# A change to a kernel

A Trainium2 kernel in raw Bass. Each change is traced through the code before it is run; then its result is given, and at the end why.

## The inputs

The reference program's inputs, by name, type and shape:

~~~text
x: float32 [3125, 128]
src: int32 [100000]
dst: int32 [100000]
edge_attr_16: float32 [100000, 16]
edge_attr_6: float32 [100000, 6]
L0_gnn_W: float32 [128, 128]
L0_gnn_a: float32 [4, 80]
L1_gnn_W_neigh: float32 [128, 128]
L1_gnn_b_neigh: float32 [128]
L1_gnn_W_self: float32 [128, 128]
L1_gnn_b_self: float32 [128]
L2_gnn_Wg: float32 [128, 128]
L2_gnn_Ws: float32 [128, 128]
L2_gnn_bg: float32 [128]
L2_gnn_W1: float32 [128, 512]
L2_gnn_b1: float32 [512]
L2_gnn_W2: float32 [512, 512]
L2_gnn_b2: float32 [512]
L2_gnn_W3: float32 [512, 128]
L2_gnn_b3: float32 [128]
L3_gnn_W: float32 [128, 128]
L3_gnn_b: float32 [128]
L3_gnn_We: float32 [6, 128]
L3_gnn_be: float32 [128]
~~~

## The kernel

This version passes the check below. Parts that the changes do not touch are left out, as marked.

~~~python
import concourse.bass as bass
from concourse import mybir
from contextlib import ExitStack
FP32 = mybir.dt.float32
BF16 = mybir.dt.bfloat16
FP16 = mybir.dt.float16
I32 = mybir.dt.int32
ALU = mybir.AluOpType
ACT = mybir.ActivationFunctionType
AX = mybir.AxisListType.X
ds = bass.ds
N = 3125
E = 100000
F = 128
# ... lines 15 to 18 left out
TS = 96
NT = -(-N // TS)
LAST = N - TS * (NT - 1)
NPAD = NT * TS
EP, EC = 125, 800
# ... lines 24 to 36 stand in the diff
E6C = 3 * EF3
OCOL = TS + E6C
HCOL = 64
FAR = 20000.0
# ... lines 41 to 47 left out
class Steps:
    def __init__(self, eng, sem):
        self.eng, self.sem, self.n, self.at = eng, sem, 0, 0
    def done(self, ins):
        ins.then_inc(self.sem, 1)
        self.n += 1
    def wait(self):
        self.eng.wait_ge(self.sem, self.at + self.n)
    def __call__(self, ins):
        self.done(ins)
        self.wait()
def gnn_stack(nc, x, src, dst, ea16, ea6, W0, a0, Wn, bn, Wsf, bs, Wg, Ws, bg, W1, b1, W2, b2, W3, b3, W4, b4, We, be, out):
    ctx = ExitStack()
    with ctx:
        def sb(name, shape, dt=FP32):
            return ctx.enter_context(nc.sbuf_tensor(name, shape, dt))
        def sem(name):
            return ctx.enter_context(nc.semaphore(name))
# ... lines 66 to 68 left out
        records = dram("records", [CH * NC, W])
        counts = dram("counts", [NT, TS, DW], FP16)
        arenaA = sb("arenaA", [128, NC * W])
        arenaB = sb("arenaB", [128, EC * W])
        arenaC = sb("arenaC", [128, 6 * EC + 500])
        ident = sb("ident", [128, 128])
        identb = sb("identb", [128, 128], BF16)
        ones = sb("ones", [128, 128])
# ... lines 77 to 85 stand in the diff
        xT, esum = arenaD[:, 0:NPAD], arenaD[:, NPAD:2 * NPAD]
        w0s = sb("w0s", [F, F])
        w0T = sb("w0T", [F, F])
        ablk = sb("ablk", [F, 2 * HEADS])
        edgeblk = sb("edgeblk", [128, 8 * HEADS])
        wcat = sb("wcat", [F, F + 2 * HEADS])
        wnT = sb("wnT", [F, F])
        wsT = sb("wsT", [F, F])
        wgs = sb("wgs", [F, 2, F])
        w4s = sb("w4s", [F, F])
        wext = sb("wext", [128, F])
        brow1 = sb("brow1", [2, F])
        brow3 = sb("brow3", [1, F])
# ... lines 99 to 107 stand in the diff
        smalls = sb("smalls", [128, 2, 48])
        ea16s = arenaA[0:EP, 0:EC * EF0]
        rec = arenaB[0:EP, :].rearrange("p (c w) -> p c w", w=W)
# ... lines 111 to 118 stand in the diff
        HE = EC // 2 * EF3
        ysflat = ys[:, :, :].rearrange("p t f -> p (t f)")
        e6h = [ysflat[0:EP, 0:HE], esum[0:EP, 0:HE]]
# ... lines 122 to 138 stand in the diff
        zerow = arenaC[:, 6 * EC - BANK:6 * EC]
        lut = arenaD[0:TS, 2 * NPAD - NC * 6:2 * NPAD].bitcast(BF16).rearrange("p (c h) -> p c h", h=12)
        o = 0
        stat = arenaC[:, o:o + UN * GR * 64].bitcast(BF16).rearrange("p (s f) -> p s f", f=128); o += UN * GR * 64
        statf = arenaC[:, o:o + UN * GR * TS].rearrange("p (s f) -> p s f", f=TS); o += UN * GR * TS
# ... lines 144 to 158 left out
        BW = BT * TS
# ... lines 160 to 163 left out
        acc = [ctx.enter_context(nc.psum_tensor(f"acc{b}", [128, BANK], FP32)) for b in range(8)]
        psT = acc[7][0:TS, 0:256].bitcast(BF16).rearrange("p (j e) -> p j e", j=GR)
        psS = acc[7][:, 256:256 + GR * HEADS * 3]
        ld_ends, ld_x, ld_e16, ld_e6, ld_w, ld_w2, ld_w3 = (
            sem(n) for n in ("ld_ends", "ld_x", "ld_e16", "ld_e6", "ld_w", "ld_w2", "ld_w3"))
        pool_step, pool_passed, consts, sent_done, e6_split = (sem(n) for n in ("pool_step", "pool_passed", "consts", "sent_done", "e6_split"))
        prep_in, prep_out = sem("prep_in"), sem("prep_out")
# ... lines 171 to 185 stand in the diff
        xh_ready, halves_ready, xT_in, xT_ready = (sem(n) for n in ("xh_ready", "halves_ready", "xT_in", "xT_ready"))
        tile_used, neigh_out, deg_in, deg_out = (sem(n) for n in ("tile_used", "neigh_out", "deg_in", "deg_out"))
        blk_ready, blk_used, out_done = sem("blk_ready"), sem("blk_used"), sem("out_done")
        mlp_in, mlp_out = sem("mlp_in"), sem("mlp_out")
        TURNS = NG // UN
        block = ctx.enter_context(nc.Block())
        @block.sync
        def _(sp):
            for lo, hi in ((0, 112), (112, EP)):
                sp.dma_start(srci[lo:hi, :], src.rearrange("(p c) -> p c", p=EP)[lo:hi, :]).then_inc(ld_ends, 16)
                sp.dma_start(dsti[lo:hi, :], dst.rearrange("(p c) -> p c", p=EP)[lo:hi, :]).then_inc(ld_ends, 16)
            sp.wait_ge(consts, 1)
            sp.dma_start(xs[0:TS, 0:NT - 1, :], x[0:TS * (NT - 1), :].rearrange("(t p) f -> p t f", p=TS)).then_inc(ld_x, 16)
            sp.dma_start(xs[0:LAST, NT - 1, :], x[TS * (NT - 1):N, :]).then_inc(ld_x, 16)
            sp.dma_start(w0s[:, :], W0).then_inc(ld_w, 16)
# ... lines 201 to 204 left out
            for j in range(8):
                sp.dma_start(edgeblk[EF0 * j:EF0 * j + EF0, HEADS * j:HEADS * j + HEADS],
                             a0[:, 2 * HF:2 * HF + EF0].rearrange("h d -> d h"), allow_slow_non_contiguous=True).then_inc(ld_w, 16)
            for lo, hi in ((0, 112), (112, EP)):
                sp.dma_start(ea16s[lo:hi, :], ea16.rearrange("(p c) d -> p (c d)", p=EP)[lo:hi, :]).then_inc(ld_e16, 16)
# ... lines 210 to 218 stand in the diff
                            (brow1[1:2, :], bs.rearrange("(a f) -> a f", a=1)),
                            (brow3[0:1, :], b3.rearrange("(a f) -> a f", a=1)),
                            (bcol[:, 0:1], bg.rearrange("(p a) -> p a", a=1)),
# ... lines 222 to 227 left out
                sp.dma_start(to, frm, allow_slow_non_contiguous=True).then_inc(ld_w2, 16)
            for k in range(TP):
                sp.wait_ge(piece_ready, k + 1)
                sp.dma_start(table[k * TT * TS:(k + 1) * TT * TS, :].rearrange("(t p) f -> p t f", p=TS),
                             tpiece).then_inc(piece_done, 16)
# ... lines 233 to 245 stand in the diff
                sp.dma_start(to, frm).then_inc(ld_w3, 16)
            for lay in range(3):
                if lay:
                    sp.wait_ge(tile_used, NT * lay)
                sp.dma_start(ring0, counts[0, :, :]).then_inc(count_in[AR], 16)
                for s in range(AR):
                    sp.dma_start(ring[:, s, :], counts[1 + s, :, :]).then_inc(count_in[s], 16)
                with sp.Fori(1, (NT - 1) // AR) as i:
                    for s in range(AR):
                        sp.wait_ge(tile_used, i * AR + (NT * lay + 2 + s - AR))
                        sp.dma_start(ring[:, s, :],
                                     counts[ds(i * AR + (1 + s), 1), :, :].rearrange("t p d -> p (t d)")).then_inc(count_in[s], 16)
            sp.wait_ge(x_ready, 4)
            sp.dma_start(out[0:TS * (NT - 1), :].rearrange("(t p) f -> p t f", p=TS), xs[0:TS, 0:NT - 1, :]).then_inc(out_done, 16)
            sp.dma_start(out[TS * (NT - 1):N, :], xs[0:LAST, NT - 1, :]).then_inc(out_done, 16)
            sp.wait_ge(out_done, 32)
        @block.gpsimd
        def _(pool):
# ... lines 264 to 270 left out
            nc.gpsimd.memset(zerob[:, :], 0.0).then_inc(consts, 1)
            step.done(nc.gpsimd.memset(ones[:, :], 1.0))
            step.done(nc.gpsimd.memset(ident[:, :], 0.0))
            step.done(nc.gpsimd.memset(degsel[:, :], 0.0))
            step(nc.gpsimd.memset(tril[:, :], 1.0))
            step.done(nc.gpsimd.affine_select(out=tril[:, :], in_=tril[:, :], compare_op=ALU.is_gt, fill=0.0,
# ... lines 277 to 288 stand in the diff
            pool.sem_inc(consts, 1)
            pool.wait_ge(ld_e6, 64)
            for k in range(2):
                e = e6h[k].rearrange("p (c d) -> p c d", d=EF3)
                to = recb[:, k * (EC // 2):(k + 1) * (EC // 2), :]
                for part in range(3):
                    at = 2 * R_E6 + EF3 * part
# ... lines 296 to 311 stand in the diff
                    pool.sem_inc(pool_passed, 1)
                    for s in range(HALF):
# ... lines 314 to 325 stand in the diff
                c0 = i * SLOTS + k * GR
                step(nc.gpsimd.tensor_copy(
                    rowid[:, k * GR:(k + 1) * GR],
                    recs[:, ds(c0, GR), R_DST:R_DST + 1].rearrange("p c w -> p (c w)").bitcast(I32)))
                pool.sem_inc(pool_passed, 1)
# ... lines 331 to 336 left out
            with pool.Fori(1, TURNS) as i:
                step.at = i * UN - UN
                for k in range(UN):
                    pool.wait_ge(msg_ready, i * UN + (k + 1 - UN))
                    gather(i, k)
        @block.tensor
        def _(pe):
            pe.wait_ge(consts, 2)
            pe.wait_ge(ld_w, 16 * (1 + 2 * HEADS + 8))
            nc.tensor.transpose(acc[0][:, 0:F], w0s[:, :], ident[:, :]).then_inc(prep_in, 1)
# ... lines 347 to 349 left out
            nc.tensor.transpose(acc[2][:, 0:F], wnT[:, :], ident[:, :]).then_inc(prep_in, 1)
            nc.tensor.transpose(acc[3][:, 0:F], wsT[:, :], ident[:, :]).then_inc(prep_in, 1)
            pe.wait_ge(prep_out, 4)
            pe.wait_ge(ld_x, 32)
            def turn_x(q, first):
                if q == 8:
                    pe.wait_ge(xT_ready, first + 1)
# ... lines 357 to 362 left out
            for t in range(NT):
                if t >= 4:
                    pe.wait_ge(prep_out, 4 + t - 3)
# ... lines 366 to 373 stand in the diff
                    last = nc.tensor.transpose(acc[5][:, k * EP:(k + 1) * EP], ein[:, k * 128:(k + 1) * 128], ident[0:EP, 0:EP])
                last.then_inc(eT_in, 1)
                pe.wait_ge(eT_out, i + 1)
                for k in range(4):
                    last = nc.tensor.matmul(acc[6][0:EP, k * 32:(k + 1) * 32], eT[:, k * EP:(k + 1) * EP], edgeblk[:, :],
# ... lines 379 to 382 left out
            pe.wait_ge(lut_in, 1)
# ... lines 384 to 386 left out
            last.then_inc(lut_pe, 1)
            pe.wait_ge(lut_act, 1)
            for k in range(24):
                if k >= 4:
                    pe.wait_ge(lut_act, k - 2)
                nc.tensor.matmul(acc[k % 4][0:TS, 0:NC // 2], s3T[:, k // 2, :], inTile[:, (k % 2) * (NC // 2):(k % 2 + 1) * (NC // 2)],
                                 start=True, stop=True).then_inc(lut_pe, 1)
            pe.wait_ge(lut_act, 25)
            pe.wait_ge(el_out, EC // 32)
            pe.wait_ge(prep_out, 4 + NT)
            pe.wait_ge(offs_read, 1)
            pe.wait_ge(zero_ready, 1)
            for b in range(7):
                last = nc.tensor.matmul(acc[b][:, :], zerob[:, :], zerow[:, :].bitcast(BF16)[:, 0:BANK], start=True, stop=False, skip_group_check=True)
            def turn_stat(i, k):
                pe.wait_ge(stat_ready, i * UN + k + 1)
                if not (isinstance(i, int) and i * UN + k == 0):
                    pe.wait_ge(looked, i * UN + k)
                for j in range(GR):
                    last = nc.tensor.transpose(psT[:, j, :], stat[:, (k % UN) * GR + j, 0:TS], identb[:, :])
                last.then_inc(turned, 1)
            def look_up(i, k):
                pe.wait_ge(dT_ready, i * UN + k + 1)
                for j in range(GR):
                    c = (i * UN + k) * GR + j
# ... lines 412 to 439 stand in the diff
            turn(0)
            with pe.Fori(1, TURNS - 1) as i:
                turn(i)
            turn(TURNS - 1, last=True)
            for lay in range(3):
# ... lines 445 to 458 left out
                def count_tile(k, tile, start):
                    for h, half in enumerate((xh, xl)):
                        for b, (at, n) in enumerate(DB):
                            last = nc.tensor.matmul(acc[b][:, 0:n], half[:, ds(k, 1), :].rearrange("p t f -> p (t f)"),
                                                    tile[:, at:at + n], start=start and h == 0, stop=False,
                                                    skip_group_check=True)
# ... lines 465 to 472 left out
                for q in range(NB):
                    tiles = range(q * BT, min(NT, q * BT + BT))
                    n = len(tiles) * TS
                    cols = slice(q * BW, q * BW + n)
                    if lay == 1:
                        at = 9 * q
# ... lines 479 to 515 left out
        def _(act):
# ... lines 517 to 524 left out
            def copy_xT(first):
                for q in range(NB):
                    n = min(NPAD - q * BW, BW)
                    act.wait_ge(xT_in, first + q + 1)
                    nc.scalar.copy(xT[:, q * BW:q * BW + n], acc[q % 8][:, 0:n]).then_inc(xT_ready, 1)
            copy_xT(0)
            for t in range(NT):
# ... lines 532 to 537 left out
                nc.scalar.copy(ssrc[:, t, :], acc[t % 4][0:TS, TW:TW + HEADS]).then_inc(prep_out, 1)
            act.wait_ge(ld_e16, 32)
            def edge_logits(i):
                nc.scalar.copy(ein[:, :], ea16s[:, ds(i * 512, 512)]).then_inc(ein_ready, 1)
                act.wait_ge(eT_in, i + 1)
                nc.scalar.copy(eT[:, :], acc[5][:, 0:4 * EP]).then_inc(eT_out, 1)
                act.wait_ge(el_in, i + 1)
                nc.scalar.copy(rec[:, ds(i * 32, 32), R_EA:R_EA + HEADS],
                               acc[6][0:EP, 0:128].rearrange("p (c h) -> p c h", h=HEADS)).then_inc(el_out, 1)
# ... lines 547 to 551 left out
            def copy_stat(i, k):
                act.wait_ge(turned, i * UN + k + 1)
                s = (k % UN) * GR
                nc.scalar.copy(dT[:, s:s + GR, :], psT[:, :, :]).then_inc(dT_ready, 1)
# ... lines 556 to 584 stand in the diff
                        copy_stat(i, k + 2)
# ... lines 586 to 606 stand in the diff
            turn(0)
            with act.Fori(1, TURNS - 1) as i:
                turn(i)
            turn(TURNS - 1, last=True)
            act.wait_ge(main_done, NC)
# ... lines 612 to 616 left out
            for lay in range(4):
# ... lines 618 to 625 left out
                if lay != 1:
                    act.wait_ge(tile_used, NT * (lay + 1))
                    for b, (at, n) in enumerate(DB):
                        nc.scalar.mul(neT[:, at:at + n], acc[b][:, 0:n], 1.0 / XS).then_inc(neigh_out, 1)
                else:
                    for q in range(NB):
                        n = min(NPAD - q * BW, BW)
                        at = 9 * q
                        act.wait_ge(mlp_in, at + 1)
                        nc.scalar.activation(h0[:, 0:n], acc[7][:, 0:n], ACT.Relu, bias=bcol[:, 0:1]).then_inc(mlp_out, 1)
                        for m in range(KH):
                            act.wait_ge(mlp_in, at + 2 + m)
                            nc.scalar.activation(h1[:, m, 0:n], acc[m][:, 0:n], ACT.Tanh, bias=bcol[:, 1 + m:2 + m]).then_inc(mlp_out, 1)
                        for m in range(KH):
                            act.wait_ge(mlp_in, at + 6 + m)
                            nc.scalar.activation(h2[:, m, 0:n], acc[4 + m][:, 0:n], ACT.Tanh, bias=bcol[:, 1 + KH + m:2 + KH + m]).then_inc(mlp_out, 1)
        @block.vector
        def _(dve):
            step = Steps(dve, dve_step)
# ... lines 645 to 687 stand in the diff
                if part < 2:
                    step(V.tensor_tensor(ssrc[:, :, :], ssrc[:, :, :], s3[:, :, :, part], ALU.subtract))
            step(V.memset(mf[0:1, 0, :], 0.0))
# ... lines 691 to 713 stand in the diff
            dve.wait_ge(maps_ready, 1)
            dve.wait_ge(consts, 3)
            dve.wait_ge(recs_in, 16)
            V.memset(zerow[:, :], 0.0).then_inc(zero_ready, 1)
            def stat_group(i, k):
# ... lines 719 to 728 stand in the diff
                z = smalls[:, k % 2, 0:16]
                z3 = z.rearrange("p (j h) -> p j h", h=HEADS)
                dve.wait_ge(src_logits, i * UN + k + 1)
                V.tensor_reduce(z, psS[:, :].rearrange("p (a b) -> p a b", b=3), AX, ALU.add).then_inc(looked, 1)
# ... lines 733 to 741 left out
                V.tensor_tensor(z3, z3, m.rearrange("p (j a) -> p j a", a=1).to_broadcast([128, GR, HEADS]), ALU.subtract).then_inc(shifted, 1)
            def messages(i, k):
# ... lines 744 to 751 left out
                if not (isinstance(i, int) and i * UN + k < 2):
                    dve.wait_ge(main_done, (i * UN + k) * GR - GR)
# ... lines 754 to 757 left out
            def one_hot(i, k, j):
                c = (i * UN + k) * GR + j
                if not (isinstance(i, int) and c < GR):
                    dve.wait_ge(main_done, c - (GR - 1))
                V.tensor_scalar(hot[j], iotad[:, :], recs[:, ds(c, 1), R_DC:R_DC + 1].rearrange("p c w -> p (c w)"),
                                None, ALU.is_equal).then_inc(hot_ready, 1)
# ... lines 764 to 781 left out
            before = step.n
            with dve.Fori(1, TURNS - 1) as i:
                step.at = i * PER_TURN - PER_TURN
                turn(i)
                assert step.n == before + PER_TURN
# ... lines 787 to 793 stand in the diff
            V.tensor_scalar(scr, yr, 0.0, None, ALU.min).then_inc(elu_in, 1)
            dve.wait_ge(elu_in, 1)
            step(V.scalar_tensor_tensor(yr, yr, 0.0, xr, ALU.max, ALU.add))
            dve.wait_ge(elu_exp, 1)
            step(V.scalar_tensor_tensor(yr, scr, -1.0, yr, ALU.add, ALU.add))
            def wide(v):
                return v.rearrange("p (t a) -> p t a", a=1).to_broadcast([TS, NT, F])
            def norm():
# ... lines 802 to 806 left out
                V.tensor_scalar(st[0:TS, 0, :], st[0:TS, 0, :], 1.0 / F, EPS, ALU.mult, ALU.add).then_inc(root_in, 1)
            for lay in range(4):
# ... lines 809 to 811 left out
                V.tensor_tensor(xr, xr, wide(st[0:TS, 2, :]), ALU.mult).then_inc(x_ready, 1)
# ... lines 813 to 816 left out
                V.scalar_tensor_tensor(xl, xr, XS, xh, ALU.mult, ALU.subtract).then_inc(halves_ready, 1)
# ... lines 818 to 858 left out
~~~

## The check

Each version is built for the chip and then run in the instruction-level simulator with its race detector on. The run must end, and the outputs must be finite and agree with the reference within bounds. A version can fail by a data race, a semaphore race, a deadlock, NaN or inf, wrong values, a read of memory that it has not written, or a refusal by the build. The simulator fills memory that was never written with NaN and refuses most reads of bytes that still belong to an earlier tile.

## Change 1, to the kernel above

~~~diff
--- before.py
+++ after.py
@@ -24,13 +24,17 @@
 CH = 128
 GR = 4
 UN = 4
-NC = -(-(E // CH + NT) // (GR * UN)) * GR * UN
+NBIN = 2 * NT
+NC = -(-(E // CH + NBIN) // (GR * UN)) * GR * UN
 NG = NC // GR
 SLOTS = GR * UN
 BANK = 512
 DW = 3136
 DB = [(b * BANK, min(BANK, DW - b * BANK)) for b in range(-(-DW // BANK))]
-CEN = 1562
+HB = 3
+LOW = HB * BANK
+HW_ = DW - LOW
+BLOCKS = [64, 96, 160, 240, 240]
 W = 16
 R_DST, R_DC, R_SL, R_EA, R_E6 = 0, 1, 2, 3, 7
 TW = F + HEADS
@@ -77,9 +81,9 @@
         zerob = sb("zerob", [128, 128], BF16)
         tril = sb("tril", [128, 128])
         degsel = sb("degsel", [128, F])
-        iotad = sb("iotad", [128, DW], FP16)
+        iotad = sb("iotad", [128, HW_], FP16)
         iotas = sb("iotas", [128, TS], BF16)
-        binid = sb("binid", [128, NT])
+        binid = sb("binid", [128, NBIN])
         xs = sb("xs", [128, NT, F])
         ys = sb("ys", [128, NT, F])
         arenaD = sb("arenaD", [128, 2 * NPAD])
@@ -99,9 +103,10 @@
         bcol = sb("bcol", [F, 1 + 2 * KH])
         ssrc = sb("ssrc", [TS, NT, HEADS])
         s3 = sb("s3", [TS, NT, HEADS, 3], BF16)
-        bins = sb("bins", [128, 8, NT])
-        binsi = sb("binsi", [128, NT], I32)
-        tmap = sb("tmap", [1, 3, NC + 1], I32)
+        bins = sb("bins", [128, 6, NBIN])
+        carry = sb("carry", [EP, NBIN])
+        binsi = sb("binsi", [128, NBIN], I32)
+        tmap = sb("tmap", [1, 2, NC + 1], I32)
         st = sb("st", [128, 3, NT])
         places = sb("places", [EP, 2, SLOTS], I32)
         rowid = sb("rowid", [128, SLOTS], I32)
@@ -111,8 +116,14 @@
         recb = arenaB[0:EP, :].bitcast(BF16).rearrange("p (c w) -> p c w", w=2 * W)
         parts = [arenaC[0:EP, k * EC:(k + 1) * EC] for k in range(6)]
         srci, dsti = parts[0].bitcast(I32), parts[1].bitcast(I32)
-        mask, cum, srcf, tidf, pos, zero = parts
-        posi, parti = parts[5].bitcast(I32), parts[1].bitcast(I32)
+        srcf, half, tidf, work, pos = parts[0], parts[1], parts[2], parts[3], parts[4]
+        posi = parts[5].bitcast(I32)
+        MB = max(BLOCKS)
+        binb = parts[0][:, 0:EC // 2].bitcast(BF16)
+        masks = [parts[0][:, EC // 2 + k * MB // 2:EC // 2 + (k + 1) * MB // 2] for k in range(2)]
+        cums = [parts[1][:, k * MB:(k + 1) * MB] for k in range(2)]
+        zero = parts[2][:, 0:MB]
+        whole = [parts[2][:, (k + 1) * MB:(k + 2) * MB].bitcast(I32) for k in range(2)]
         eT = arenaC[:, 6 * EC:6 * EC + 4 * EP]
         ein = xT[0:EP, 0:512]
         batch = xT[0:EP, 512:512 + 2 * SLOTS * W].rearrange("p (h s w) -> p h s w", h=2, s=SLOTS)
@@ -122,17 +133,20 @@
         TP = 3
         TT = NT // TP
         tpiece = ysflat[0:TS, HE:HE + TT * TW].rearrange("p (t w) -> p t w", w=TW)
-        SP_ = 24
-        sent = esum[:, HE:HE + NC // SP_ * W].rearrange("p (c w) -> p c w", w=W)
+        SC = (NPAD - HE) // W
+        PADS = -(-NC // SC)
+        sent = esum[:, HE:HE + SC * W].rearrange("p (c w) -> p c w", w=W)
         mf = arenaC[0:NT, 0:3 * (NC + 1)].rearrange("p (k c) -> p k c", k=3)
         s3T = arenaC[0:NT, 3 * (NC + 1):3 * (NC + 1) + 6 * TS].bitcast(BF16).rearrange("p (k s) -> p k s", k=12)
+        assert 3 * (NC + 1) + 6 * TS <= 5 * EC
         inTile = arenaC[0:NT, 6 * EC:6 * EC + NC // 2].bitcast(BF16)
         endc = bins[0:NT, 0, 0:2]
+        beside = bins[0:NT, 1, 0:NT]
         recs = arenaA[:, :].rearrange("p (c w) -> p c w", w=W)
         recsb = arenaA[:, :].bitcast(BF16).rearrange("p (c w) -> p c w", w=2 * W)
-        hot = [arenaB[:, s * DW // 2:(s + 1) * DW // 2].bitcast(FP16) for s in range(GR)]
-        o = GR * DW // 2
-        stage = arenaB[0:TS, o:o + DW].bitcast(FP16); o += DW
+        hot = [arenaB[:, s * HW_ // 2:(s + 1) * HW_ // 2].bitcast(FP16) for s in range(GR)]
+        o = GR * HW_ // 2
+        stage = arenaB[0:TS, o:o + DW // 2].bitcast(FP16); o += DW // 2
         msg = arenaB[:, o:o + 2 * GR * F].rearrange("p (s f) -> p s f", f=F); o += 2 * GR * F
         gt = arenaB[:, o:o + SLOTS * TW].rearrange("p (s w) -> p s w", w=TW); o += SLOTS * TW
         assert o <= EC * W
@@ -171,15 +185,17 @@
         piece_ready, piece_done = sem("piece_ready"), sem("piece_done")
         ein_ready, eT_in, eT_out, el_in, el_out = (sem(n) for n in ("ein_ready", "eT_in", "eT_out", "el_in", "el_out"))
         dve_step, act_step, act_passed = sem("dve_step"), sem("act_step"), sem("act_passed")
-        totals_ready, prefix_in, rank_done = (sem(n) for n in ("totals_ready", "prefix_in", "rank_done"))
+        totals_ready, prefix_in = (sem(n) for n in ("totals_ready", "prefix_in"))
         maps_ready, recs_in = sem("maps_ready"), sem("recs_in")
         scattered = [sem(f"scattered{h}") for h in range(2)]
         gathered = [sem(f"gathered{s}") for s in range(SLOTS)]
         stat_ready, statf_ready, turned, dT_ready = (sem(n) for n in ("stat_ready", "statf_ready", "turned", "dT_ready"))
         src_logits, looked, shifted, exped, msg_ready = (sem(n) for n in ("src_logits", "looked", "shifted", "exped", "msg_ready"))
-        hot_ready, main_done, evac_done, stage_free, stored = (
-            sem(n) for n in ("hot_ready", "main_done", "evac_done", "stage_free", "stored"))
-        lut_in, lut_pe, lut_act, banks_free = (sem(n) for n in ("lut_in", "lut_pe", "lut_act", "banks_free"))
+        hot_ready, main_done, copied, six_out, six_zero, released = (
+            sem(n) for n in ("hot_ready", "main_done", "copied", "six_out", "six_zero", "released"))
+        half_out, half_stored, half_free = ([sem(f"{n}{h}") for h in ("low", "high")] for n in ("out_", "stored_", "free_"))
+        ranked = sem("ranked")
+        lut_in, lut_pe, lut_act = (sem(n) for n in ("lut_in", "lut_pe", "lut_act"))
         offs_read, zero_ready, chunk_ids, esum_ready = (sem(n) for n in ("offs_read", "zero_ready", "chunk_ids", "esum_ready"))
         count_in = [sem(f"count_in{s}") for s in range(AR + 1)]
         elu_in, elu_exp, root_in, root_out, x_ready = (sem(n) for n in ("elu_in", "elu_exp", "root_in", "root_out", "x_ready"))
@@ -210,9 +226,10 @@
                 for k in range(2):
                     sp.dma_start(e6h[k][lo:hi, :],
                                  ea6.rearrange("(p c) d -> p (c d)", p=EP)[lo:hi, k * HE:(k + 1) * HE]).then_inc(ld_e6, 16)
-            for k in range(SP_):
-                sp.dma_start(records.rearrange("(p c) w -> p c w", c=NC)[:, k * (NC // SP_):(k + 1) * (NC // SP_), :],
-                             sent).then_inc(sent_done, 16)
+            for k in range(PADS):
+                n = min(SC, NC - k * SC)
+                sp.dma_start(records.rearrange("(p c) w -> p c w", c=NC)[:, k * SC:k * SC + n, :],
+                             sent[:, 0:n, :]).then_inc(sent_done, 16)
             for to, frm in ((wnT[:, :], Wn), (wsT[:, :], Wsf),
                             (wgs[:, 0, :], Wg), (wgs[:, 1, :], Ws), (w4s[:, :], W4),
                             (brow1[0:1, :], bn.rearrange("(a f) -> a f", a=1)),
@@ -233,13 +250,14 @@
             for h in range(2):
                 sp.wait_ge(scattered[h], 8 * EC)
             sp.dma_start(arenaA[:, :], records.rearrange("(p c) w -> p (c w)", c=NC)).then_inc(recs_in, 16)
-            sp.sem_inc(stage_free, 2)
+            for h in range(2):
+                sp.sem_inc(half_free[h], 1)
             with sp.Fori(0, NT) as t:
-                sp.wait_ge(evac_done, t + 1)
-                sp.dma_start(counts[ds(t, 1), :, :].rearrange("t p d -> p (t d)"),
-                             stage[:, ds((t % 2) * DW, DW)]).then_inc(stored, 16)
-                sp.wait_ge(stored, t * 16 + 16)
-                sp.sem_inc(stage_free, 1)
+                for h, (lo, hi) in enumerate(((0, LOW), (LOW, DW))):
+                    sp.wait_ge(half_out[h], t + 1)
+                    sp.dma_start(counts[ds(t, 1), :, lo:hi].rearrange("t p d -> p (t d)"), stage[:, lo:hi]).then_inc(half_stored[h], 16)
+                    sp.wait_ge(half_stored[h], t * 16 + 16)
+                    sp.sem_inc(half_free[h], 1)
             sp.wait_ge(main_done, NC)
             sp.wait_ge(msg_ready, NG)
             for to, frm in ((w1s, W1), (w2s, W2.rearrange("(k p) n -> p k n", p=F)), (w3s, W3.rearrange("(k p) n -> p k n", p=F))):
@@ -277,12 +295,12 @@
                                               base=0, pattern=[[1, 128]], channel_multiplier=-1))
             step.done(nc.gpsimd.affine_select(out=degsel[:, :], in_=degsel[:, :], compare_op=ALU.not_equal, fill=1.0,
                                               base=-OCOL, pattern=[[0, F]], channel_multiplier=1))
-            step.done(nc.gpsimd.iota(binid[:, :], pattern=[[1, NT]], base=0, channel_multiplier=0,
+            step.done(nc.gpsimd.iota(binid[:, :], pattern=[[1, NBIN]], base=0, channel_multiplier=0,
                                      allow_small_or_imprecise_dtypes=True))
             step(nc.gpsimd.affine_select(out=ident[:, :], in_=ident[:, :], compare_op=ALU.not_equal, fill=1.0,
                                          base=0, pattern=[[-1, 128]], channel_multiplier=1))
             nc.gpsimd.tensor_copy(identb[:, :], ident[:, :]).then_inc(consts, 1)
-            step.done(nc.gpsimd.iota(iotad[:, :], pattern=[[1, DW]], base=-CEN, channel_multiplier=0,
+            step.done(nc.gpsimd.iota(iotad[:, :], pattern=[[1, HW_]], base=0, channel_multiplier=0,
                                      allow_small_or_imprecise_dtypes=True))
             step(nc.gpsimd.iota(iotas[:, :], pattern=[[1, TS]], base=0, channel_multiplier=0,
                                      allow_small_or_imprecise_dtypes=True))
@@ -296,16 +314,12 @@
                     step(nc.gpsimd.tensor_copy(to[:, :, at:at + EF3], e))
                     if part < 2:
                         step(nc.gpsimd.tensor_tensor(e, e, to[:, :, at:at + EF3], ALU.subtract))
-            pool.wait_ge(sent_done, 16 * SP_)
-            pool.wait_ge(rank_done, 1)
-            nc.gpsimd.iota(mf[:, 1, :], pattern=[[1, NC + 1]], base=0, channel_multiplier=0,
-                           allow_small_or_imprecise_dtypes=True).then_inc(chunk_ids, 1)
-            pool.wait_ge(el_out, EC // 32)
+            pool.wait_ge(sent_done, 16 * PADS)
             HALF = SLOTS
             def scatter(i):
                 for h in range(2):
                     c0 = i * (2 * HALF) + h * HALF
-                    if not isinstance(i, int):
+                    if not (isinstance(i, int) and i == 0):
                         pool.wait_ge(scattered[h], i * (16 * HALF))
                     step.done(nc.gpsimd.tensor_copy(places[:, h, :], posi[:, ds(c0, HALF)]))
                     step(nc.gpsimd.tensor_copy(batch[:, h, :, :], rec[:, ds(c0, HALF), :]))
@@ -314,12 +328,25 @@
                         nc.gpsimd.indirect_dma_start(
                             out=records, out_offset=bass.IndirectOffsetOnAxis(ap=places[:, h, s:s + 1], axis=0),
                             in_=batch[:, h, s, :], in_offset=None).then_inc(scattered[h], 16)
-            scatter(0)
-            with pool.Fori(1, EC // (2 * HALF)) as i:
-                step.at = i * 4 - 4
-                scatter(i)
-            step.n += 2 * (EC // HALF) - 8
+            start = 0
+            before = step.n
+            for blk, cols in enumerate(BLOCKS):
+                pool.wait_ge(ranked, blk + 1)
+                pool.wait_ge(el_out, (start + cols) // 32)
+                if start + cols == EC:
+                    nc.gpsimd.iota(mf[:, 1, :], pattern=[[1, NC + 1]], base=0, channel_multiplier=0,
+                                   allow_small_or_imprecise_dtypes=True).then_inc(chunk_ids, 1)
+                first, end = start // (2 * HALF), (start + cols) // (2 * HALF)
+                if blk == 0:
+                    scatter(0)
+                    first = 1
+                step.n = before + 4
+                with pool.Fori(first, end) as i:
+                    step.at = i * 4 - 4
+                    scatter(i)
+                start += cols
             step.at = 0
+            step.n = before + 2 * (EC // HALF)
             pool.wait_ge(recs_in, 16)
             pool.wait_ge(piece_done, 16 * TP)
             def gather(i, k):
@@ -366,8 +393,8 @@
                 nc.tensor.matmul(acc[t % 4][0:TS, 0:F + 2 * HEADS], xT[:, t * TS:(t + 1) * TS], wcat[:, :],
                                  start=True, stop=True).then_inc(prep_in, 1)
             pe.wait_ge(totals_ready, 1)
-            nc.tensor.matmul(acc[4][0:EP, 0:NT], tril[0:EP, 0:EP], bins[0:EP, 0, :], start=True, stop=True)
-            nc.tensor.matmul(acc[4][:, 64:64 + NT], ones[0:EP, :], bins[0:EP, 0, :], start=True, stop=True).then_inc(prefix_in, 1)
+            nc.tensor.matmul(acc[4][0:EP, 0:NBIN], tril[0:EP, 0:EP], bins[0:EP, 0, :], start=True, stop=True)
+            nc.tensor.matmul(acc[4][:, 128:128 + NBIN], ones[0:EP, :], bins[0:EP, 0, :], start=True, stop=True).then_inc(prefix_in, 1)
             def edge_logits(i):
                 pe.wait_ge(ein_ready, i + 1)
                 for k in range(4):
@@ -412,28 +439,42 @@
                     last = nc.tensor.matmul(psS[:, j * 12:(j + 1) * 12], dT[:, (k % UN) * GR + j, :],
                                             lut[:, ds(c, 1), :].rearrange("p c h -> p (c h)"), start=True, stop=True)
                 last.then_inc(src_logits, 1)
-            def main(i, k, chunks):
-                pe.wait_ge(msg_ready, i * UN + k + 1)
-                pe.wait_ge(statf_ready, i * UN + k + 1)
-                for j in chunks:
-                    c = (i * UN + k) * GR + j
-                    s = (k % UN) * GR + j
-                    pe.wait_ge(banks_free, c + 1)
-                    pe.wait_ge(hot_ready, c + 1)
-                    for b, (at, n) in enumerate(DB):
-                        nc.tensor.matmul(acc[b][:, 0:n], stat[:, s, :], hot[j][:, at:at + n], start=False, stop=False,
-                                         skip_group_check=True)
-                    nc.tensor.matmul(acc[6][0:TS, HCOL:HCOL + F], statf[:, s, :], msg[:, (k % 2) * GR + j, :],
-                                     start=False, stop=False, skip_group_check=True).then_inc(main_done, 1)
+            def products(i, k, j, high):
+                s = (k % UN) * GR + j
+                pe.wait_ge(hot_ready, (i * UN + k) * GR + (j + 1))
+                for b, (at, n) in enumerate(DB[HB:] if high else DB[:HB]):
+                    nc.tensor.matmul(acc[b + HB * high][:, 0:n], stat[:, s, :], hot[j][:, b * BANK:b * BANK + n],
+                                     start=False, stop=False, skip_group_check=True)
+                nc.tensor.matmul(acc[6][0:TS, HCOL:HCOL + F], statf[:, s, :], msg[:, (k % 2) * GR + j, :],
+                                 start=False, stop=False, skip_group_check=True).then_inc(main_done, 1)
+            def group(i, k, ahead, chunk):
+                for j in range(GR):
+                    chunk(j)
+                    if ahead and j == 0:
+                        turn_stat(i, k + 2)
+                    if ahead and j == 1:
+                        look_up(i, k + 2)
             def turn(i, last=False):
                 for k in range(UN):
-                    main(i, k, (0,))
-                    if not (last and k + 2 >= UN):
-                        turn_stat(i, k + 2)
-                    main(i, k, (1,))
-                    if not (last and k + 2 >= UN):
-                        look_up(i, k + 2)
-                    main(i, k, (2, 3))
+                    ahead = not (last and k + 2 >= UN)
+                    pe.wait_ge(msg_ready, i * UN + k + 1)
+                    pe.wait_ge(statf_ready, i * UN + k + 1)
+                    code = pe.value_load(tmap[0:1, 1, ds(i * UN + k, 1)], min_val=0, max_val=NBIN + 1)
+                    with pe.If(code == 0):
+                        def chunk(j):
+                            own = pe.value_load(tmap[0:1, 0, ds((i * UN + k) * GR + j, 1)], min_val=1, max_val=NBIN + 1)
+                            pe.wait_ge(released, own)
+                            with pe.If(own % 2 == 1):
+                                products(i, k, j, 0)
+                            with pe.Else():
+                                products(i, k, j, 1)
+                        group(i, k, ahead, chunk)
+                    with pe.Else():
+                        pe.wait_ge(released, code)
+                        with pe.If(code % 2 == 1):
+                            group(i, k, ahead, lambda j: products(i, k, j, 0))
+                        with pe.Else():
+                            group(i, k, ahead, lambda j: products(i, k, j, 1))
             for k in range(2):
                 turn_stat(0, k)
                 look_up(0, k)
@@ -556,29 +597,43 @@
                 if not (isinstance(i, int) and i * UN + k < UN):
                     act.wait_ge(main_done, (i * UN + k) * GR - (UN - 1) * GR)
                 nc.scalar.copy(statf[:, s:s + GR, :], stat[:, s:s + GR, 0:TS]).then_inc(statf_ready, 1)
+            def evacuate(code, high):
+                banks = list(enumerate(DB))[HB:2 * HB] if high else list(enumerate(DB))[:HB]
+                for b, (at, n) in banks:
+                    last = nc.scalar.copy(stage[:, at:at + n], acc[b][0:TS, 0:n])
+                last.then_inc(copied, 1)
+                act.wait_ge(copied, code)
+                for b, (at, n) in banks:
+                    last = nc.scalar.copy(acc[b][0:TS, 0:n], zerow[0:TS, 0:n])
+                last.then_inc(half_out[high], 1)
             def check_chunk(i, k, j):
                 c = (i * UN + k) * GR + j
-                ends = act.value_load(tmap[0:1, 1, ds(c, 1)], min_val=0, max_val=1)
-                with act.If(ends != 0):
-                    tile = act.value_load(tmap[0:1, 0, ds(c, 1)], min_val=0, max_val=NT - 1)
+                now = act.value_load(tmap[0:1, 0, ds(c, 1)], min_val=1, max_val=NBIN + 1)
+                then = act.value_load(tmap[0:1, 0, ds(c + 1, 1)], min_val=1, max_val=NBIN + 1)
+                with act.If(now != then):
+                    code = act.value_load(tmap[0:1, 0, ds(c, 1)], min_val=1, max_val=NBIN)
+                    order = (code + 1) // 2
                     act.wait_ge(main_done, c + 1)
-                    act.wait_ge(stage_free, tile + 1)
-                    for b, (at, n) in enumerate(DB):
-                        nc.scalar.copy(stage[:, ds((tile % 2) * DW + at, n)], acc[b][0:TS, 0:n])
-                    nc.scalar.copy(ys[0:TS, ds(tile, 1), :].rearrange("p t f -> p (t f)"), acc[6][0:TS, HCOL:HCOL + F]).then_inc(act_step, 1)
-                    act.wait_ge(act_step, tile + 1)
-                    for b in range(7):
-                        n = BANK if b < 6 else HCOL + F
-                        last = nc.scalar.copy(acc[b][0:TS, 0:n], zerow[0:TS, 0:n])
-                    last.then_inc(evac_done, 1)
-                    act.wait_ge(evac_done, tile + 1)
-                    act.sem_inc(act_passed, 1)
-                act.sem_inc(banks_free, 1)
+                    with act.If(now % 2 == 1):
+                        act.wait_ge(half_free[0], order)
+                        evacuate(code, 0)
+                    with act.Else():
+                        act.wait_ge(half_free[1], order)
+                        nc.scalar.copy(stage[:, 2 * LOW:DW], acc[6][0:TS, 0:DW - 2 * LOW])
+                        nc.scalar.copy(ys[0:TS, ds(order - 1, 1), :].rearrange("p t f -> p (t f)"), acc[6][0:TS, HCOL:HCOL + F]).then_inc(six_out, 1)
+                        act.wait_ge(six_out, order)
+                        nc.scalar.copy(acc[6][0:TS, 0:HCOL + F], zerow[0:TS, 0:HCOL + F]).then_inc(six_zero, 1)
+                        act.wait_ge(six_zero, order)
+                        act.wait_ge(half_out[0], order)
+                        act.sem_inc(released, 1)
+                        evacuate(code, 1)
+                        act.wait_ge(half_out[1], order)
+                        act.sem_inc(released, 1)
             def turn(i, last=False):
                 for k in range(UN):
                     if not (last and k + 1 >= UN):
                         exp_group(i, k + 1)
-                    ending = act.value_load(tmap[0:1, 2, ds(i * UN + k, 1)], min_val=0, max_val=GR)
+                    ending = act.value_load(tmap[0:1, 1, ds(i * UN + k + NG, 1)], min_val=0, max_val=GR)
                     with act.If(ending != 0):
                         check_chunk(i, k, 0)
                     if not (last and k + 2 >= UN):
@@ -586,21 +641,7 @@
                     with act.If(ending != 0):
                         for j in range(1, GR):
                             check_chunk(i, k, j)
-                    with act.If(ending == 0):
-                        act.sem_inc(banks_free, GR)
-            act.wait_ge(lut_pe, 1)
-            for k in range(2):
-                last = nc.scalar.copy(s3T[:, k * 6:k * 6 + 6, :], acc[k][0:NT, :].bitcast(BF16)[:, 0:6 * TS].rearrange("p (k s) -> p k s", k=6))
-            last.then_inc(lut_act, 1)
-            for k in range(24):
-                act.wait_ge(lut_pe, k + 2)
-                last = nc.scalar.copy(lut[:, (k % 2) * (NC // 2):(k % 2 + 1) * (NC // 2), k // 2], acc[k % 4][0:TS, 0:NC // 2])
-                last.then_inc(lut_act, 1)
-            act.wait_ge(lut_act, 25)
-            act.sem_inc(lut_in, 1)
-            act.wait_ge(maps_ready, 1)
-            act.wait_ge(zero_ready, 1)
-            act.sem_inc(banks_free, 1)
+            act.sem_inc(released, 2)
             copy_stat(0, 0)
             exp_group(0, 0)
             copy_stat(0, 1)
@@ -645,43 +686,66 @@
             V = nc.vector
             dve.wait_ge(ld_ends, 64)
             step.done(V.tensor_copy(rec[:, :, R_DST].bitcast(I32), dsti))
-            step.done(V.tensor_scalar(rec[:, :, R_DC], dsti, float(-CEN), None, ALU.add))
-            step.done(V.tensor_copy(srcf, srci))
-            step(V.tensor_scalar(pos.bitcast(I32), srci, 5, None, ALU.logical_shift_right))
-            step(V.tensor_scalar(tidf, pos.bitcast(I32), 1.0 / 3, -1.0 / 3, ALU.mult, ALU.add))
+            step.done(V.tensor_copy(work, srci))
+            step.done(V.tensor_scalar(pos, dsti, float(LOW), -float(LOW), ALU.is_ge, ALU.mult))
+            step(V.tensor_scalar(posi, srci, 5, None, ALU.logical_shift_right))
+            step.done(V.tensor_tensor(rec[:, :, R_DC], pos, dsti, ALU.add))
+            step(V.tensor_scalar(tidf, posi, 1.0 / 3, -1.0 / 3, ALU.mult, ALU.add))
             step(V.tensor_scalar(tidf, tidf, RNE, None, ALU.add))
             step(V.tensor_scalar(tidf, tidf, -RNE, None, ALU.add))
-            step(V.scalar_tensor_tensor(rec[:, :, R_SL], tidf, float(-TS), srcf, ALU.mult, ALU.add))
+            step(V.scalar_tensor_tensor(rec[:, :, R_SL], tidf, float(-TS), work, ALU.mult, ALU.add))
+            step.done(V.tensor_scalar(half, pos, -1023.0 / LOW, 1.0, ALU.mult, ALU.add))
+            step(V.tensor_scalar(work, pos, -0.5 / LOW, None, ALU.mult))
+            step.done(V.tensor_tensor(work, work, tidf, ALU.add))
+            dve.wait_ge(consts, 2)
+            step.wait()
+            for t in range(NT):
+                step(V.scalar_tensor_tensor(pos, tidf, binid[0:EP, t:t + 1], half, ALU.is_equal, ALU.mult,
+                                            accum_out=bins[0:EP, 1, t:t + 1]))
+            step(V.tensor_copy(binsi[0:EP, 0:NT], bins[0:EP, 1, 0:NT]))
+            step.done(V.tensor_scalar(binsi[0:EP, NT:NBIN], binsi[0:EP, 0:NT], 10, None, ALU.logical_shift_right))
+            step.done(V.tensor_scalar(binb, work, 2.0, None, ALU.mult))
+            step(V.tensor_scalar(binsi[0:EP, 0:NT], binsi[0:EP, 0:NT], 1023, None, ALU.bitwise_and))
             step.done(V.memset(zero, 0.0))
-            step(V.memset(pos, 0.0))
-            dve.wait_ge(consts, 2)
-            for b in range(NT):
-                step(V.tensor_scalar(mask, tidf, binid[0:EP, b:b + 1], 0.0, ALU.is_equal, ALU.add, accum_out=bins[0:EP, 0, b:b + 1]))
-            V.tensor_copy(bins[0:EP, 1, :], bins[0:EP, 0, :]).then_inc(totals_ready, 1)
+            V.tensor_copy(bins[0:EP, 0, :].rearrange("p (t h) -> p h t", h=2),
+                          binsi[0:EP, :].rearrange("p (h t) -> p h t", h=2)).then_inc(totals_ready, 1)
+            dve.wait_ge(totals_ready, 1)
+            step.wait()
             dve.wait_ge(prefix_in, 1)
-            step(V.tensor_scalar(bins[:, 2, :], acc[4][:, 64:64 + NT], float(CH - 1), None, ALU.add))
+            step(V.tensor_scalar(bins[:, 2, :], acc[4][:, 128:128 + NBIN], float(CH - 1), None, ALU.add))
             step(V.tensor_copy(binsi[:, :], bins[:, 2, :]))
             step(V.tensor_scalar(binsi[:, :], binsi[:, :], 7, None, ALU.logical_shift_right))
+            step.done(V.memset(bins[:, 5, :], 0.0))
             step(V.tensor_copy(bins[:, 3, :], binsi[:, :]))
             step(V.tensor_scalar(bins[:, 3, :], bins[:, 3, :], 1.0, None, ALU.max))
-            step(V.memset(bins[:, 5, :], 0.0))
             step(V.tensor_tensor_scan(bins[:, 4, :], bins[:, 3, :], bins[:, 5, :], 0.0, ALU.add, ALU.add))
-            step(V.tensor_tensor(bins[:, 6, :], bins[:, 4, :], bins[:, 3, :], ALU.subtract))
-            step(V.tensor_scalar(bins[:, 6, :], bins[:, 6, :], float(CH), -1.0, ALU.mult, ALU.add))
-            V.tensor_tensor(bins[0:EP, 7, :], bins[0:EP, 6, :], acc[4][0:EP, 0:NT], ALU.add).then_inc(offs_read, 1)
+            step(V.tensor_tensor(bins[:, 2, :], bins[:, 4, :], bins[:, 3, :], ALU.subtract))
+            step(V.tensor_scalar(bins[:, 2, :], bins[:, 2, :], float(CH), -1.0, ALU.mult, ALU.add))
+            V.tensor_tensor(carry[:, :], bins[0:EP, 2, :], acc[4][0:EP, 0:NBIN], ALU.add).then_inc(offs_read, 1)
             dve.wait_ge(offs_read, 1)
-            for b in range(NT):
-                step(V.tensor_scalar(mask, tidf, binid[0:EP, b:b + 1], None, ALU.is_equal))
-                step(V.tensor_tensor_scan(cum, mask, zero, bins[0:EP, 7, b:b + 1], ALU.add, ALU.add))
-                step(V.tensor_tensor(cum, cum, mask, ALU.mult))
-                step(V.tensor_tensor(pos, pos, cum, ALU.add))
-            step(V.tensor_copy(posi, pos))
-            step.done(V.tensor_scalar(parti, posi, CH - 1, None, ALU.bitwise_and))
-            step(V.tensor_scalar(mask.bitcast(I32), posi, 7, None, ALU.logical_shift_right))
-            step(V.tensor_copy(srcf, mask.bitcast(I32)))
-            step(V.tensor_copy(tidf, parti))
-            step(V.scalar_tensor_tensor(pos, tidf, float(NC), srcf, ALU.mult, ALU.add))
-            V.tensor_copy(posi, pos).then_inc(rank_done, 1)
+            start = 0
+            for cols in BLOCKS:
+                at = slice(start, start + cols)
+                for b in range(0, NBIN, 2):
+                    for u in range(2):
+                        step.done(V.tensor_scalar(masks[u].bitcast(BF16)[:, 0:cols], binb[:, at], binid[0:EP, b + u:b + u + 1], None, ALU.is_equal))
+                    step.wait()
+                    for u in range(2):
+                        step.done(V.tensor_tensor_scan(cums[u][:, 0:cols], masks[u].bitcast(BF16)[:, 0:cols], zero[:, 0:cols],
+                                                       carry[:, b + u:b + u + 1], ALU.add, ALU.add))
+                    step.wait()
+                    for u in range(2):
+                        step.done(V.tensor_copy(carry[:, b + u:b + u + 1], cums[u][:, cols - 1:cols]))
+                        step(V.copy_predicated(pos[:, at], masks[u].bitcast(mybir.dt.int16)[:, 0:cols], cums[u][:, 0:cols]))
+                step(V.tensor_copy(posi[:, at], pos[:, at]))
+                step.done(V.tensor_scalar(whole[0][:, 0:cols], posi[:, at], CH - 1, None, ALU.bitwise_and))
+                step(V.tensor_scalar(whole[1][:, 0:cols], posi[:, at], 7, None, ALU.logical_shift_right))
+                step.done(V.tensor_copy(cums[0][:, 0:cols], whole[0][:, 0:cols]))
+                step(V.tensor_copy(cums[1][:, 0:cols], whole[1][:, 0:cols]))
+                step(V.scalar_tensor_tensor(pos[:, at], cums[0][:, 0:cols], float(NC), cums[1][:, 0:cols], ALU.mult, ALU.add))
+                V.tensor_copy(posi[:, at], pos[:, at]).then_inc(ranked, 1)
+                start += cols
+            dve.wait_ge(ranked, len(BLOCKS))
             dve.wait_ge(prep_out, 4 + NT)
             for part in range(3):
                 step(V.tensor_copy(s3[:, :, :, part], ssrc[:, :, :]))
@@ -691,23 +755,24 @@
             dve.wait_ge(chunk_ids, 1)
             for k in range(2):
                 if k:
-                    step(V.tensor_copy(bins[:, 5, :], bins[:, 4, :]))
-                    step(V.memset(bins[:, 5, NT - 1:NT], FAR))
+                    step(V.tensor_copy(beside, bins[0:NT, 4, 1:NBIN:2]))
+                    step(V.memset(beside[:, NT - 1:NT], FAR))
                 else:
-                    step(V.tensor_tensor(bins[:, 5, :], bins[:, 4, :], bins[:, 3, :], ALU.subtract))
-                step(V.tensor_tensor(bins[0:NT, 6, :], bins[0:NT, 5, :], ident[0:NT, 0:NT], ALU.mult))
-                step(V.tensor_reduce(endc[:, k:k + 1], bins[0:NT, 6, :], AX, ALU.add))
+                    step(V.tensor_tensor(beside, bins[0:NT, 4, 0:NBIN:2], bins[0:NT, 3, 0:NBIN:2], ALU.subtract))
+                step(V.tensor_tensor(bins[0:NT, 2, 0:NT], beside, ident[0:NT, 0:NT], ALU.mult))
+                step(V.tensor_reduce(endc[:, k:k + 1], bins[0:NT, 2, 0:NT], AX, ALU.add))
             step(V.tensor_scalar(mf[:, 2, 0:NC], mf[:, 1, 0:NC], endc[:, 0:1], None, ALU.is_ge))
             dve.wait_ge(el_out, EC // 32)
             V.scalar_tensor_tensor(inTile, mf[:, 1, 0:NC], endc[:, 1:2], mf[:, 2, 0:NC], ALU.is_lt, ALU.mult).then_inc(lut_in, 1)
-            for b in range(NT):
+            for b in range(NBIN):
                 step(V.scalar_tensor_tensor(mf[0:1, 0, :], mf[0:1, 1, :], bins[0:1, 4, b:b + 1], mf[0:1, 0, :], ALU.is_ge, ALU.add))
-            m = mf[0:1, 0, :]
-            step.done(V.tensor_scalar(tmap[:, 0, 0:NC], m[:, 0:NC], float(NT - 1), None, ALU.min))
-            step.done(V.tensor_tensor(tmap[:, 1, 0:NC], m[:, 1:NC + 1], m[:, 0:NC], ALU.subtract))
-            m4 = m[:, 0:NC].rearrange("p (g j) -> p g j", j=GR)
-            e4 = m[:, 1:NC + 1].rearrange("p (g j) -> p g j", j=GR)
-            step(V.tensor_tensor(tmap[:, 2, 0:NG].rearrange("p (g j) -> p g j", j=1), e4[:, :, GR - 1:GR], m4[:, :, 0:1], ALU.subtract))
+            step.done(V.tensor_scalar(tmap[:, 0, :], mf[0:1, 0, :], 1.0, None, ALU.add))
+            m4 = mf[0:1, 0, 0:NC].rearrange("p (g j) -> p g j", j=GR)
+            e4 = mf[0:1, 0, 1:NC + 1].rearrange("p (g j) -> p g j", j=GR)
+            one = mf[0:1, 2, 0:NG].rearrange("p (g j) -> p g j", j=1)
+            step.done(V.tensor_tensor(tmap[:, 1, NG:2 * NG].rearrange("p (g j) -> p g j", j=1), e4[:, :, GR - 1:GR], m4[:, :, 0:1], ALU.subtract))
+            step(V.tensor_tensor(one, m4[:, :, GR - 1:GR], m4[:, :, 0:1], ALU.is_equal))
+            step(V.scalar_tensor_tensor(tmap[:, 1, 0:NG].rearrange("p (g j) -> p g j", j=1), m4[:, :, 0:1], 1.0, one, ALU.add, ALU.mult))
             dve.wait_ge(lut_in, 2)
             step(V.memset(stat[:, :, :], 0.0))
             V.memset(stat[:, :, OCOL:OCOL + 2], 1.0).then_inc(maps_ready, 1)
@@ -719,10 +784,9 @@
                 s = (k % UN) * GR
                 if not (isinstance(i, int) and i * UN + k < UN):
                     dve.wait_ge(main_done, (i * UN + k) * GR - (UN - 1) * GR)
-                for j in range(GR):
-                    c = (i * UN + k) * GR + j
-                    V.tensor_scalar(stat[:, s + j, 0:TS], iotas[:, :], recs[:, ds(c, 1), R_SL:R_SL + 1].rearrange("p c w -> p (c w)"),
-                                    None, ALU.is_equal)
+                V.tensor_tensor(stat[:, s:s + GR, 0:TS],
+                                iotas[:, :].rearrange("p (a f) -> p a f", a=1).to_broadcast([128, GR, TS]),
+                                recs[:, ds((i * UN + k) * GR, GR), R_SL:R_SL + 1].to_broadcast([128, GR, TS]), ALU.is_equal)
                 V.tensor_copy(stat[:, s:s + GR, TS:OCOL],
                               recsb[:, ds((i * UN + k) * GR, GR), 2 * R_E6:2 * R_E6 + E6C]).then_inc(stat_ready, 1)
             def logits(i, k):
@@ -787,7 +851,8 @@
             step.at = 0
             step.n = before + PER_TURN * (TURNS - 2)
             turn(TURNS - 1, last=True)
-            dve.wait_ge(evac_done, NT)
+            for h in range(2):
+                dve.wait_ge(half_out[h], NT)
             dve.wait_ge(esum_ready, 1)
             step.done(V.memset(neT[:, DW:NPAD], 0.0))
             V.memset(esum[:, DW:NPAD], 0.0).then_inc(esum_ready, 1)
~~~

### Trace

1. The hunks, in order.
- Constants: NBIN = 66, NC from 816 to 848, HB = 3, LOW = 1536, HW_ = 1600, BLOCKS.
- SBUF tensors: iotad, binid, bins, carry, binsi and tmap are resized or added.
- Views: arenaC scratch (half, work, binb, masks, cums, zero, whole), sent, hot, stage, beside.
- Semaphores: rank_done, evac_done, stage_free, stored and banks_free go. copied, six_out, six_zero, released, ranked and the half_* pairs come. lut_in, lut_pe and lut_act stay.
- SP: padding DMAs in PADS pieces; counts stored in two halves.
- Pool: iota sizes; scatter in blocks behind ranked.
- PE: prefix matmuls over 66 columns of acc[4]; products selected by parity with value_load and If.
- ACT: evacuate and check_chunk rewritten; a block after `turn` is deleted and replaced by `act.sem_inc(released, 2)`.
- DVE: binning, ranking, tmap and one tensor_tensor for stat; the final waits.

2. Space. E // CH is 781, and 781 + 66 = 847 rounds to 848. Per partition, arenaA grows 32·16·4 = 2048 bytes, binid 132, bins (396−264)·4 = 528, carry 264, binsi 132. iotad shrinks by 1536·2 = 3072, and tmap goes from 2451 to 1698 words, −3012. The net is −2980 bytes. inTile needs 424 of 500 words. mf and s3T need 3·849 + 576 = 3123, within the asserted 4000. Space is no issue.

3. Padding. The kernel has `HE = EC // 2 * EF3`, and EF3's definition is left out; six features (the name ea6) would give HE = 2400. Then SC = 768/16 = 48 and PADS = 18, the last piece holding 848 − 816 = 32 columns. Pool's `wait_ge(sent_done, 16 * PADS)` takes its count from the same loop bound. It closes.

4. DVE binning. Is `half` right? `pos` is 0 or −1536, so half is 1 or 1024. A partition has 800 edges, so the low count stays under 1024 and the `& 1023` / `>> 10` split is exact. `binb` overwrites parts[0] only after `step(V.scalar_tensor_tensor(rec[:, :, R_SL], ...))` has waited, and srci was read before that. `zero` overwrites tidf after the counting loop, whose every trip is a `step`. The reordered tensor_copy increments totals_ready, for which PE waits. Closed by those waits.

5. Ranking. Does copy_predicated leave `pos` unset? It was written by the counting loop, and each edge falls in one of 66 bins, so each column is replaced. The mask view is int16 over the BF16 mask, the same 2-byte element. The Trainium skill gives CopyPredicated as a VectorE instruction but states no mask dtype rule. In a pair u = 0, 1, each carry copy and predicated copy follows `step.wait()` after the scans. Each block ends in `.then_inc(ranked, 1)`.

6. Pool scatter. Block ends are 64, 160, 320, 560, 800. Block 0 runs scatter(0), then i = 1; later trips are 2..4, 5..9, 10..16, 17..24. Block 3 ends at column 544, below 560, and block 4 resumes at 17·32 = 544. el_out thresholds are 2, 5, 10, 17, 25, covering each trip. At trip i the counter base is before + 4 + 4i − 4 = before + 4i, matching four steps per trip. The iota into mf row 1 overlays parts[1] and parts[2], but only after ranked reaches 5, when DVE has left those scratch columns. It closes.

7. Prefix matmuls. acc[4] columns 0:66 and 128:194 are disjoint and nothing accumulates across the two. DVE reads them after prefix_in. Sound.

8. The deleted ACT block, with its waits. Removed lines include:
`act.wait_ge(lut_pe, 1)`, two copies into s3T with `last.then_inc(lut_act, 1)`, then `for k in range(24)` copying into `lut` with `last.then_inc(lut_act, 1)`, then `act.wait_ge(lut_act, 25)` and `act.sem_inc(lut_in, 1)`.
Is the work moved elsewhere? Among the added lines, s3T occurs in its size assert, and lut_act only in the semaphore declaration. No added line copies into s3T or lut, or increments lut_act.

9. Who still waits? PE, untouched by the diff, has `pe.wait_ge(lut_in, 1)`, then `last.then_inc(lut_pe, 1)`, `pe.wait_ge(lut_act, 1)`, the 24-trip loop with `pe.wait_ge(lut_act, k - 2)`, and `pe.wait_ge(lut_act, 25)`. The removed block supplied 1 + 24 = 25 increments, exactly the total waited for. Could a left-out line supply them? The old total already matches the last wait, and left-out lines are unchanged; an extra increment there would have let the old waits pass early. lut_act therefore stays at 0.

10. Following it by hand. DVE's inTile instruction raises lut_in to 1. PE passes that wait, transposes s3, raises lut_pe to 1 and stops at `pe.wait_ge(lut_act, 1)`. DVE goes on to `dve.wait_ge(lut_in, 2)`; its second increment was the removed `act.sem_inc(lut_in, 1)`, so lut_in stays at 1. DVE never sets maps_ready. ACT, after `act.sem_inc(released, 2)`, enters copy_stat(0, 0) and waits for `turned`, which PE raises only after its stopped point. SP waits at `half_out[0]` for ACT, and Pool's gathers in `pool.Fori(1, TURNS)` need msg_ready from DVE. All stop.

11. Remaining places. `half_free`, `released` and the code parity are met later than the stop. Codes 1..66 pair as order = (code + 1) // 2, so low and high halves of one tile share an order. copied reaches code after each evacuation, since each adds one in bin order. hot plus stage plus msg and gt has its own assert `o <= EC * W`. stage is 1568 words in FP16, i.e. 3136 elements, which fits DW. The nested PE If and value_load operands are in SBUF. Nothing there is met sooner.

12. Weighing. The binning, ranking and scatter that run before the stop each close on a wait. The fault that is certain on every schedule is the lost producer of lut_act and of the second lut_in: PE and DVE wait for ever, and the other engines behind them. A build refusal of a new operand form is the main alternative, without a printed line to support it. The forecast is a deadlock.

Verdict before the run: it deadlocks (chance of passing: 3 in 100).

### Result

The version deadlocked.

~~~text
DeadlockException: Deadlock detected!
simulate(): machine quiescent with 48 timeline(s) still parked — deadlock:
  core 0 I-12917: parked on SemWait { wait: SyncWait { sync_type: semaphore, id: 168, ant_name: Some("lut_in"), wait_mode: sem_ge_imm, wait_value: Some(2), wait_reg: None }, receive_overhead_ns: 7 }
  core 0 I-13901: parked on SemWait { wait: SyncWait { sync_type: semaphore, id: 161, ant_name: Some("out_low"), wait_mode: sem_ge_reg, wait_value: None, wait_reg: Some("SP_tmp_132") }, receive_overhead_ns: 0 }
  core 0 I-13944: parked on SemWait { wait: SyncWait { sync_type: semaphore, id: 154, ant_name: Some("msg_ready"), wait_mode: sem_ge_reg, wait_value: None, wait_reg: Some("Pool_tmp_1270") }, receive_overhead_ns: 8 }
  core 0 I-1527: parked on SemWait { wait: SyncWait { sync_type: semaphore, id: 170, ant_name: Some("lut_act"), wait_mode: sem_ge_imm, wait_value: Some(1), wait_reg: None }, receive_overhead_ns: 29 }
[cut]
~~~

## Trying a fix

Steps 8 to 10 already found this. The message's lut_act wait for 1 is PE's, and its lut_in wait for 2 is DVE's. The out_low and msg_ready waits stand behind them. The repair must restore ACT's deleted copies, increments and readiness waits before `released` rises.

~~~diff
--- before.py
+++ after.py
@@ -642,4 +642,16 @@
                         for j in range(1, GR):
                             check_chunk(i, k, j)
+            act.wait_ge(lut_pe, 1)
+            for k in range(2):
+                last = nc.scalar.copy(s3T[:, k * 6:k * 6 + 6, :], acc[k][0:NT, :].bitcast(BF16)[:, 0:6 * TS].rearrange("p (k s) -> p k s", k=6))
+            last.then_inc(lut_act, 1)
+            for k in range(24):
+                act.wait_ge(lut_pe, k + 2)
+                last = nc.scalar.copy(lut[:, (k % 2) * (NC // 2):(k % 2 + 1) * (NC // 2), k // 2], acc[k % 4][0:TS, 0:NC // 2])
+                last.then_inc(lut_act, 1)
+            act.wait_ge(lut_act, 25)
+            act.sem_inc(lut_in, 1)
+            act.wait_ge(maps_ready, 1)
+            act.wait_ge(zero_ready, 1)
             act.sem_inc(released, 2)
             copy_stat(0, 0)
~~~

The copies supply 1 + 24 increments of lut_act and the second of lut_in, while maps_ready and zero_ready guard tmap and zerow. Each lookup half has 424 columns, within a bank. lut now starts at 6336 - 5088 = 1248, past batch, which ends at 1024. The main risk is that the parity-selected products and evacuation, or a left-out use of act_step, were never reached before. Their printed counts agree, so a pass is likely. Chance of passing: 88 in 100.

The patched version passed the check.

The run confirms that the restored block ends the deadlock and that nothing behind it fails the check; the patched version was not run on a chip. The patch cures the fault and gives up no part of the change. It does not show that ACT's "readiness waits" must return: `turned`, awaited next in `copy_stat`, already comes after `zero_ready` and `maps_ready`. In the forecast, `act.sem_inc(lut_in, 1)`, not "The copies", supplies the second `lut_in`.

## Why change 1 failed

The rule is in the code: a wait whose count the remaining increments cannot reach never ends. Before the change, ACT's block between its `turn` and `copy_stat(0, 0)` made all 25 increments of `lut_act` and the second increment of `lut_in`, and filled `s3T` and `lut` before the increments that announce them. The first increment of `lut_in` is DVE's own and remains. A chip would hang too (not run); the Trainium skill on debugging hangs lists unsatisfiable semaphore waits among the usual causes.

The trace in hindsight. The forecast was right. Steps 8 to 10 decided it.

Step 8 is false in "s3T occurs in its size assert": the added line is `assert 3 * (NC + 1) + 6 * TS <= 5 * EC` and does not name `s3T`; no added line does. The conclusion stands.

Step 9's "PE, untouched by the diff" holds only for the lines it quotes: the diff changes PE's prefix matmuls and its main products and `turn`, as steps 1 and 7 say. The conclusion stands there too.

Step 10's "transposes s3" rests on left-out PE lines.

The patched version, which differs from the failing one only by the restored block, settles the open doubt about the mask view in `copy_predicated` for the build and simulator.

To carry over. When a change removes lines from an engine's code, list every buffer that they wrote and every semaphore that they raised. Then check that the increments left, taken together, reach the count of each remaining wait, and that each remaining read still has its data written before it.
